# A change to a kernel

A Trainium2 kernel in raw Bass. Each change is traced through the code before it is run; then its result is given, and at the end why.

## The inputs

From the reference program:

~~~python
kernel_name = 'mk_flamingo_gated_d1_seqx_r4_4b00b1'
~~~

The reference program's inputs, by name, type and shape:

~~~text
x: float32 [8, 256, 512]
fside_S2_0: float32 [256]
ctx_2048: float32 [8, 256, 512]
g_xattn: float32 [1]
g_ffn: float32 [1]
L0_xattn_k: float32 [32, 512]
L0_ffn_router_w: float32 [512, 8]
L0_ffn_gate_w: float32 [8, 512, 1024]
L0_ffn_up_w: float32 [8, 512, 1024]
L0_ffn_down_w: float32 [8, 1024, 512]
~~~

## The kernel

This version passes the check below. Parts that the changes do not touch are left out, as marked.

~~~python
import concourse.bass as bass
from concourse import mybir
from contextlib import ExitStack
def flamingo_layer_kernel(
    nc: bass.Bass,
    x_rows: bass.AP,
    ctx_cols: bass.AP,
    skip: bass.AP,
    g_xattn: bass.AP,
    g_ffn: bass.AP,
    k: bass.AP,
    router_w: bass.AP,
    gate_w: bass.AP,
    up_w: bass.AP,
    down_w: bass.AP,
    out: bass.AP,
):
    f32 = mybir.dt.float32
    f32r = mybir.dt.float32r
    i32 = mybir.dt.int32
    ALU = mybir.AluOpType
    ACT = mybir.ActivationFunctionType
    AX = mybir.AxisListType.X
    P = 128
    G, _, L = x_rows.shape
    H = k.shape[0]
    J = 8
    NB = P // (2 * J)
    LB = L // P
    COL = NB * J * J
    E, _, I = gate_w.shape
    IB = I // P
    TILES = G + E - 1
    EPS = 1e-5
    KPAD = P + L
    CH = 4
    CW = LB * I // CH
    MW = CH * CW
    kpad = nc.dram_tensor("kpad", [H, KPAD], f32)
    strips = nc.dram_tensor("strips", [H, P, L], f32)
    x2_dram = nc.dram_tensor("x2_dram", [G, P, L], f32)
    xn2_dram = nc.dram_tensor("xn2_dram", [G, P, L], f32)
    sorted_x = nc.dram_tensor("sorted_x", [TILES * P, L], f32)
    sorted_y = nc.dram_tensor("sorted_y", [TILES * P, L], f32)
    base = (nc.sbuf_base + 31) // 32 * 32
    place = [base]
    def put(name, shape, dt=f32, at=None):
        size = 4
        for n in shape[1:]:
            size *= n
        size = (size + 31) // 32 * 32
        if at is None:
            at = place
        t = nc.alloc_sbuf_tensor_at(name, shape, dt, offset=at[0])
        at[0] += size
        return t
    ident = put("ident", [P, P])
    ones = put("ones", [P, P])
    upper = put("upper", [P, P])
    skip_b = put("skip_b", [P, G * 2 * J])
    router = put("router", [P, LB, E])
    e_minus = put("e_minus", [P, E])
    iota_e = put("iota_e", [P, E])
    bounds = put("bounds", [P, G])
# ... lines 65 to 68 left out
    pos = put("pos", [P, G], i32)
    tile_q = put("tile_q", [1, TILES], i32)
    load_e = put("load_e", [1, E], i32)
    end_q = put("end_q", [1, E], i32)
    mark_pool = put("mark_pool", [P, 1])
    mark_dve = put("mark_dve", [P, 1])
    stats = put("stats", [P, 6])
    mv1 = put("mv1", [P, 2])
# ... lines 77 to 80 left out
    ve2 = put("ve2", [P, 1])
    sd2 = put("sd2", [P, 1])
    rs2 = put("rs2", [P, 1])
    skip_w = put("skip_w", [P, LB * NB, 2])
    raw = put("raw", [P, CH, CW])
    gate_at = place[0]
    gate = put("gate", [P, 4 * MW], f32r)
    up_at = place[0]
    up = put("up", [P, 4 * MW], f32r)
    down_at = place[0]
    down_hi = put("down_hi", [P, MW], f32r)
    down_lo = put("down_lo", [P, MW], f32r)
    ffn_at = place[0]
    xs = put("xs", [P, L])
    xT_hi = put("xT_hi", [P, LB, P], f32r)
    xT_lo = put("xT_lo", [P, LB, P], f32r)
    silu = put("silu", [P, I])
    hid = put("hid", [P, I])
    hT_hi = put("hT_hi", [P, IB, P], f32r)
    hT_lo = put("hT_lo", [P, IB, P], f32r)
    ys = put("ys", [P, L])
    att = [gate_at]
    kv = put("kv", [P, 2, LB * COL], f32, att)
    kv_hi = put("kv_hi", [P, 2, 2, LB * COL], f32r, att)
    kv_lo = put("kv_lo", [P, 2, 2, LB * COL], f32r, att)
# ... lines 106 to 115 left out
    cT = put("cT", [P, 2, LB * P], f32, att)
    cK = put("cK", [P, 2, LB * P], f32, att)
    vc = put("vc", [P, LB * P], f32, att)
    zero = put("zero", [P, L], f32, att)
    rt = [ffn_at]
    xn_all = put("xn_all", [P, G, L], f32, [gate_at + 2 * MW * 4])
    best = put("best", [P, G], f32, rt)
    hot = put("hot", [P, G, E], f32, rt)
    cand = put("cand", [P, G, E], f32, rt)
# ... lines 125 to 139 left out
    last_q = put("last_q", [P, E], f32, rt)
    past = put("past", [P, TILES, E], f32, rt)
    tq_f = put("tq_f", [P, TILES], f32, rt)
    fin = [gate_at]
    y_all = put("y_all", [P, G, L], f32, fin)
    x2_all = put("x2_all", [P, G, L], f32, fin)
    ctx = ExitStack()
    with ctx:
        def sem(name):
            return ctx.enter_context(nc.semaphore(name))
        psum = [ctx.enter_context(nc.psum_tensor(f"bank{n}", [P, 512], f32)) for n in range(4)]
        pairs = [ctx.enter_context(nc.psum_tensor(f"pair{n}", [P, 1024], f32)) for n in range(2)]
# ... lines 152 to 156 left out
        s_const = sem("s_const")
        s_kzero = sem("s_kzero")
        s_kcopy = sem("s_kcopy")
        s_strip = [sem(f"s_strip{n}") for n in range(3)]
        s_zfill = sem("s_zfill")
# ... lines 162 to 170 left out
        s_wraw = [sem(f"s_wraw{n}") for n in range(CH)]
        s_whi = sem("s_whi")
# ... lines 173 to 188 left out
        s_add = sem("s_add")
# ... lines 190 to 200 left out
        def wait(eng, s, value):
            if isinstance(value, int) and value <= 0:
                return
            eng.wait_ge(s, value)
        def stages(eng, body):
            body(0, 0, 0)
            body(1, 1, 0)
            with eng.Fori(1, G // 2 - 1) as pair:
                body(2 * pair, 0, pair)
                body(2 * pair + 1, 1, pair)
            body(G - 2, 0, G // 2 - 1)
            body(G - 1, 1, G // 2 - 1)
        def blk(g, size=1):
            if isinstance(g, int):
                return slice(g * size, (g + 1) * size)
            return bass.ds(g * size, size)
        def known(g, test):
            return test(g) if isinstance(g, int) else True
        s_ready = [sem(f"s_ready_{n}") for n in ("gate", "up", "down")]
        def weight_chunk(kind, e, c):
            if kind < 2:
                w = gate_w if kind == 0 else up_w
                return w[blk(e), c * P:(c + 1) * P, :].rearrange("o p n -> (o p) n")
            rows = down_w[blk(e), 2 * c * P:(2 * c + 2) * P, :]
            return rows.rearrange("o (k p) n -> p (o k) n", p=P)
        def raw_chunk(kind, c):
            return raw[:, c, :] if kind < 2 else raw[:, c, :].rearrange("p (k n) -> p k n", k=2)
        GATE, UP, DOWN = range(3)
        def load_matrix(eng, kind, e, before=None, q_before=0):
            for c in range(CH):
                if before is not None:
                    eng.wait_ge(s_ready[before], q_before * CH + (c + 1))
                eng.dma_start(raw_chunk(kind, c), weight_chunk(kind, e, c)).then_inc(s_wraw[c], 16)
        def slot_parts(kind, slot, c):
            if kind == 2:
                return down_hi[:, c * CW:(c + 1) * CW], down_lo[:, c * CW:(c + 1) * CW]
            w = gate if kind == 0 else up
            o = slot * 2 * MW + c * CW
            return w[:, o:o + CW], w[:, o + MW:o + MW + CW]
        def split_matrix(eng, kind, slot, count):
            for c in range(CH):
                hi, lo = slot_parts(kind, slot, c)
                eng.wait_ge(s_wraw[c], (count + 1) * 16)
                nc.gpsimd.tensor_tensor(mark_pool[:, :], ones[:, 0:1], ones[:, 0:1], ALU.mult)
                nc.gpsimd.tensor_scalar(hi, raw[:, c, :], 1.0, 1.0, ALU.mult, ALU.mult).then_inc(s_whi, 1)
                eng.wait_ge(s_whi, count * CH + (c + 1))
                nc.gpsimd.tensor_tensor(lo, raw[:, c, :], hi.bitcast(f32), ALU.subtract).then_inc(s_ready[kind], 1)
        with nc.Block() as block:
            @block.sync
            def _(eng):
                def rows(dram, g):
                    return dram[blk(g), :, :].rearrange("o p n -> (o p) n")
                def load_x(g, u, n):
                    wait(eng, s_xn, g - 1)
                    eng.dma_start(x_in[:, u, :], rows(x_rows, g)).then_inc(s_x[u], 16)
                def load_cK(g, u):
                    wait(eng, s_kv, 2 * (g - 1))
                    wait(eng, s_skip, g - 1)
                    eng.dma_start(cK[:, u, :], rows(ctx_cols, g)).then_inc(s_cK[u], 16)
                def load_cT(g, u):
                    wait(eng, s_p, (g - 1) * 2 * LB)
                    wait(eng, s_skp, g - 1)
                    eng.dma_start(cT[:, u, :], rows(ctx_cols, g)).then_inc(s_c[u], 16)
                def strip_of(g):
                    return bass.AP(kpad, 2 * g * KPAD + P, [[KPAD, 2], [-1, P], [1, L]])
                STRIP_PARTS = [range(1), range(1, G // 2), range(G // 2, G)]
                def make_strips(part):
                    for a in STRIP_PARTS[part]:
                        eng.dma_start(strips[2 * a:2 * a + 2, :, :], strip_of(a)).then_inc(s_strip[part], 16)
# ... lines 270 to 276 left out
                def store_x2(g, u):
                    eng.wait_ge(s_x2, g + 1)
                    eng.dma_start(rows(x2_dram, g), x_res[:, u, :]).then_inc(s_x2st[u], 16)
                def store_xn2(g):
                    eng.wait_ge(s_xn2, g + 1)
                    eng.dma_start(rows(xn2_dram, g), xn2[:, :]).then_inc(s_xnst, 16)
                def stage(g, u, n):
# ... lines 284 to 295 left out
                    if isinstance(g, int) and g == 0:
                        make_strips(2)
                    if isinstance(g, int) and g == G - 2:
                        load_matrix(eng, GATE, 0)
                        for t in range(TILES):
                            eng.dma_start(sorted_x[t * P:(t + 1) * P, :], zero[:, :]).then_inc(s_zfill, 16)
                eng.dma_start(kpad[:, P:KPAD], k).then_inc(s_kcopy, 16)
                load_x(0, 0, 0)
                eng.wait_ge(s_const, 1)
                eng.dma_start(kpad[:, 0:P], zero[0:H, 0:P]).then_inc(s_kzero, 16)
                load_x(1, 1, 0)
                load_cK(0, 0)
                eng.wait_ge(s_kcopy, 16)
                eng.wait_ge(s_kzero, 16)
                make_strips(0)
                load_t(0)
                make_strips(1)
                eng.dma_start(tanh_x[:, :], bass.AP(g_xattn.tensor, 0, [[0, P], [1, 1]])).then_inc(s_small, 16)
                eng.dma_start(tanh_f[:, :], bass.AP(g_ffn.tensor, 0, [[0, P], [1, 1]])).then_inc(s_small, 16)
                eng.dma_start(skip_b[:, :], bass.AP(skip.tensor, 0, [[0, P], [1, G * 2 * J]])).then_inc(s_small, 16)
                eng.dma_start(router[:, :, :], router_w.rearrange("(b p) e -> p b e", p=P)).then_inc(s_small, 16)
                stages(eng, stage)
                for g in (G - 2, G - 1):
# ... lines 319 to 322 left out
                eng.wait_ge(s_xnst, 16 * G)
                eng.wait_ge(s_zfill, 16 * TILES)
            @block.gpsimd
            def _(eng):
                nc.gpsimd.memset(zero[:, :], 0.0).then_inc(s_const, 1)
                nc.gpsimd.memset(ident[:, :], 0.0).then_inc(s_const, 1)
                nc.gpsimd.memset(ones[:, :], 1.0).then_inc(s_const, 1)
                eng.wait_ge(s_const, 3)
                nc.gpsimd.affine_select(out=ident[:, :], in_=ident[:, :], compare_op=ALU.not_equal, fill=1.0,
                                        base=0, pattern=[[-1, P]], channel_multiplier=1).then_inc(s_const, 1)
                nc.gpsimd.affine_select(out=upper[:, :], in_=ones[:, :], compare_op=ALU.is_gt, fill=0.0,
                                        base=0, pattern=[[1, P]], channel_multiplier=-1).then_inc(s_const, 1)
                for t, base0, step in ((e_minus, 1 - E, 1), (iota_e, 0, 1), (bounds, 0, P), (iota_t, 0, 1)):
                    nc.gpsimd.iota(t[:, :], pattern=[[step, t.shape[1]]], base=base0, channel_multiplier=0,
                                   allow_small_or_imprecise_dtypes=True).then_inc(s_const, 1)
                def outer(g, u, n, hh):
                    h = 2 * g + hh
# ... lines 340 to 375 left out
                def before_conv(g, u, n):
                    outer(g, u, n, 0)
                    skip_first(g, u)
                    outer(g, u, n, 1)
# ... lines 380 to 392 left out
                def root1(g):
                    act.wait_ge(s_var1, g + 1)
                    nc.scalar.activation(sd1[:, :], ve1[:, :], ACT.Sqrt).then_inc(s_sd1, 1)
                def strip_hi(g, u):
                    act.wait_ge(s_t, 16 * (g + 1))
                    wait(act, s_y, (g - 1) * 2 * LB)
                    nc.scalar.activation(t_hi[:, u, :, :], t_raw[:, :, :], ACT.Copy).then_inc(s_thi, 1)
# ... lines 400 to 409 left out
                def logits_out(g):
                    act.wait_ge(s_log, g + 1)
                    nc.scalar.activation(logits[:, blk(g), :].rearrange("p o e -> p (o e)"), log_bank, ACT.Copy)\
                        .then_inc(s_logc, 1)
                def root2(g):
                    act.wait_ge(s_var2, g + 1)
                    nc.scalar.activation(sd2[:, :], ve2[:, :], ACT.Sqrt).then_inc(s_sd2, 1)
# ... lines 417 to 503 left out
                def ln2_first(g, u):
                    dve.wait_ge(s_x2, g + 1)
                    norm_first(x_res[:, u, :], mv2, ve2, s_var2, s_ln2, g)
                def ln2_last(g, u):
                    wait(dve, s_x2tr, g)
                    wait(dve, s_xnst, 16 * g)
                    norm_last(xn2[:, :], x_res[:, u, :], mv2, sd2, rs2, s_sd2, s_xn2, s_ln2, g)
# ... lines 511 to 553 left out
            def _(pe):
# ... lines 555 to 559 left out
                def v_in(g):
                    pe.wait_ge(s_xn, g + 1)
                    wait(pe, s_vT, g)
                    transposes(v_bank, xn, s_vtr)
                def conv(g, u, hh, blocks):
                    h = 2 * g + hh
                    for lb in blocks:
                        if lb == 0:
                            pe.wait_ge(s_klo, h + 1)
                            if hh == 0:
                                pe.wait_ge(s_tlo, g + 1)
                        wait(pe, s_p, (h - 1) * LB + lb + 1)
                        for mb in range(lb + 1):
                            d = lb - mb
                            for n, (t, v) in enumerate(((t_hi, kv_hi), (t_hi, kv_lo), (t_lo, kv_hi))):
                                last = nc.tensor.matmul(
                                    y_bank[lb][:, :], t[:, u, hh, d * P:(d + 1) * P],
                                    v[:, u, hh, mb * COL:(mb + 1) * COL],
                                    start=(mb == 0 and n == 0), stop=(mb == lb and n == 2))
                        last.then_inc(s_y, 1)
# ... lines 580 to 586 left out
                def sum_heads(g, u):
# ... lines 588 to 591 left out
                    for lb in range(LB):
                        for i in terms:
                            last = nc.tensor.matmul(att_bank[:, lb * P:(lb + 1) * P],
                                                    prod[:, u, i, lb * P:(lb + 1) * P], ident[:, :],
                                                    start=(i == 0), stop=(i == J), is_transpose=True)
                    last.then_inc(s_att, 1)
                def x2_in(g):
                    pe.wait_ge(s_xn2, g + 1)
                    wait(pe, s_xn2T, g)
                    transposes(x2T_bank, xn2, s_x2tr)
# ... lines 602 to 612 left out
                    if before:
                        x2_in(g - 1)
                    conv(g, u, 1, (3,))
                pe.wait_ge(s_const, 5)
                v_in(0)
                v_in(1)
                stages(pe, stage)
# ... lines 620 to 625 left out
        s_cnt = sem("s_cnt")
        s_pos = sem("s_pos")
        s_tab = sem("s_tab")
        s_scat = [sem(f"s_scat{n}") for n in range(G)]
        s_rt = sem("s_rt")
        with nc.Block() as block:
            @block.sync
            def _(eng):
                for n in range(4):
                    q = G // 4
                    eng.dma_start(xn_all[:, n * q:(n + 1) * q, :],
                                  xn2_dram[n * q:(n + 1) * q, :, :].rearrange("g p n -> p g n")).then_inc(s_xall[n], 16)
                load_matrix(eng, UP, 0, GATE, 0)
                load_matrix(eng, DOWN, 0, UP, 0)
            @block.scalar
            def _(act):
                for kind in (GATE, UP, DOWN):
                    for c in range(CH):
                        act.wait_ge(s_wraw[c], 16 * (kind + 1))
                        nc.scalar.activation(slot_parts(kind, 0, c)[0], raw[:, c, :], ACT.Copy).then_inc(s_whi, 1)
            @block.tensor
            def _(pe):
                pe.wait_ge(s_hot, 1)
                flat = hot[:, :, :].rearrange("p g e -> p (g e)")
                nc.tensor.matmul(psum[0][:, 0:G * E], upper[:, :], flat, start=True, stop=True)
                nc.tensor.matmul(psum[1][:, 0:G * E], ones[:, :], flat, start=True, stop=True).then_inc(s_cnt, 1)
            @block.vector
            def _(dve):
                done = [0]
                def step(instruction):
                    done[0] += 1
                    instruction.then_inc(s_rt, 1)
                    dve.wait_ge(s_rt, done[0])
                V = nc.vector
# ... lines 660 to 718 left out
                V.tensor_copy(load_e[:, :], sel_e[0:1, :])
                V.tensor_copy(end_q[:, :], sel_end[0:1, :])
                V.tensor_copy(tile_q[:, :], tq_f[0:1, :]).then_inc(s_tab, 1)
                for kind in (GATE, UP, DOWN):
                    for c in range(CH):
                        hi, lo = slot_parts(kind, 0, c)
                        dve.wait_ge(s_whi, kind * CH + c + 1)
                        V.tensor_tensor(lo, raw[:, c, :], hi.bitcast(f32), ALU.subtract).then_inc(s_ready[kind], 1)
            @block.gpsimd
            def _(eng):
                eng.wait_ge(s_pos, 1)
                for g in range(G):
                    if g % (G // 4) == 0:
                        eng.wait_ge(s_xall[g // (G // 4)], 16)
                    nc.gpsimd.indirect_dma_start(
                        out=sorted_x[:, :], out_offset=bass.IndirectOffsetOnAxis(ap=pos[:, g:g + 1], axis=0),
                        in_=xn_all[:, g, :], in_offset=None).then_inc(s_scat[g], 16)
                for g in range(G):
                    eng.wait_ge(s_scat[g], 16)
        gate_bank = pairs[0]
        up_bank = pairs[1]
        x_bank, out_bank = psum[0], psum[1]
        h_bank = psum[2:4]
        s_xs = sem("s_xs")
        s_xtr = sem("s_xtr")
        s_xhi = sem("s_xhi")
        s_xlo = sem("s_xlo")
        s_gate = sem("s_gate")
        s_up = sem("s_up")
        s_down = sem("s_down")
        s_silu = sem("s_silu")
        s_hid = sem("s_hid")
        s_htr = sem("s_htr")
        s_hhi = sem("s_hhi")
        s_hlo = sem("s_hlo")
        s_ys = sem("s_ys")
        s_yst = sem("s_yst")
        FIRST = 5
        def tiles(eng, body):
            body(0)
            with eng.Fori(1, TILES - 1) as t:
                body(t)
            body(TILES - 1)
        with nc.Block() as block:
            @block.sync
            def _(eng):
                def expert(q):
                    return eng.value_load(load_e[0:1, blk(q)], min_val=0, max_val=E - 1)
                second_e = expert(1)
                load_matrix(eng, GATE, second_e, DOWN, 0)
                load_matrix(eng, UP, second_e, GATE, 1)
                def load_three(q, before, q_before):
                    ahead = expert(q + 2)
                    load_matrix(eng, GATE, ahead, before, q_before)
                    load_matrix(eng, UP, ahead, GATE, q + 2)
                    load_matrix(eng, DOWN, expert(q + 1), UP, q + 2)
                load_three(0, UP, 1)
                with eng.Fori(1, E - 2) as q:
                    load_three(q, DOWN, q)
                load_matrix(eng, DOWN, expert(E - 1), DOWN, E - 2)
            @block.gpsimd
            def _(eng):
                split_matrix(eng, GATE, 1, 3)
                split_matrix(eng, UP, 1, 4)
                with eng.Fori(0, E // 2 - 1) as pair:
                    for u in range(2):
                        q = 2 * pair + u
                        end = eng.value_load(end_q[0:1, blk(q)], min_val=1, max_val=TILES)
                        eng.wait_ge(s_gate, end)
                        split_matrix(eng, GATE, u, 3 * q + FIRST)
                        eng.wait_ge(s_up, end)
                        split_matrix(eng, UP, u, 3 * q + (FIRST + 1))
                        eng.wait_ge(s_down, end)
                        split_matrix(eng, DOWN, 0, 3 * q + (FIRST + 2))
                end = eng.value_load(end_q[0:1, E - 2:E - 1], min_val=1, max_val=TILES)
                eng.wait_ge(s_down, end)
                split_matrix(eng, DOWN, 0, 3 * E - 1)
            @block.scalar
            def _(act):
                def load(t):
                    act.dma_start(xs[:, :], sorted_x[blk(t, P), :]).then_inc(s_xs, 16)
                def high_x(t):
                    act.wait_ge(s_xtr, t + 1)
                    nc.scalar.activation(xT_hi[:, :, :].rearrange("p b t -> p (b t)"), x_bank[:, :], ACT.Copy)\
                        .then_inc(s_xhi, 1)
                def out_tile(t):
                    act.wait_ge(s_down, t + 1)
                    wait(act, s_yst, 16 * t)
                    nc.scalar.activation(ys[:, :], out_bank[:, :], ACT.Copy, scale=tanh_f[:, 0:1]).then_inc(s_ys, 1)
                    act.wait_ge(s_ys, t + 1)
                    act.dma_start(sorted_y[blk(t, P), :], ys[:, :]).then_inc(s_yst, 16)
                def tile(t):
                    act.wait_ge(s_gate, t + 1)
                    wait(act, s_hid, t)
                    nc.scalar.activation(silu[:, :], gate_bank[:, :], ACT.Silu).then_inc(s_silu, 1)
                    if known(t, lambda t: t < TILES - 1):
                        high_x(t + 1)
                    if known(t, lambda t: t < TILES - 2):
                        load(t + 2)
                    if known(t, lambda t: t > 0):
                        out_tile(t - 1)
                    act.wait_ge(s_htr, t + 1)
                    for n in range(2):
                        last = nc.scalar.activation(
                            hT_hi[:, n * LB:(n + 1) * LB, :].rearrange("p b t -> p (b t)"), h_bank[n][:, :], ACT.Copy)
                    last.then_inc(s_hhi, 1)
                load(0)
                high_x(0)
                load(1)
                tile(0)
                with act.Fori(1, TILES - 2) as t:
                    tile(t)
                tile(TILES - 2)
                tile(TILES - 1)
                out_tile(TILES - 1)
                act.wait_ge(s_yst, 16 * TILES)
            @block.vector
            def _(dve):
                def low_x(t):
                    dve.wait_ge(s_xhi, t + 1)
                    nc.vector.tensor_tensor(xT_lo[:, :, :].rearrange("p b t -> p (b t)"), x_bank[:, :],
                                            xT_hi[:, :, :].rearrange("p b t -> p (b t)").bitcast(f32),
                                            ALU.subtract).then_inc(s_xlo, 1)
                def tile(t):
                    dve.wait_ge(s_silu, t + 1)
                    dve.wait_ge(s_up, t + 1)
                    wait(dve, s_htr, t)
                    nc.vector.tensor_tensor(hid[:, :], up_bank[:, :], silu[:, :], ALU.mult).then_inc(s_hid, 1)
                    if known(t, lambda t: t < TILES - 1):
                        low_x(t + 1)
                    dve.wait_ge(s_hhi, t + 1)
                    for n in range(2):
                        last = nc.vector.tensor_tensor(
                            hT_lo[:, n * LB:(n + 1) * LB, :].rearrange("p b t -> p (b t)"), h_bank[n][:, :],
                            hT_hi[:, n * LB:(n + 1) * LB, :].rearrange("p b t -> p (b t)").bitcast(f32),
                            ALU.subtract)
                    last.then_inc(s_hlo, 1)
                low_x(0)
                tiles(dve, tile)
            @block.tensor
            def _(pe):
                def expert_of(t):
                    return pe.value_load(tile_q[0:1, blk(t)], min_val=0, max_val=E - 1)
                def x_in_array(t):
                    pe.wait_ge(s_xs, 16 * (t + 1))
                    wait(pe, s_xlo, t)
                    for b in range(LB):
                        last = nc.tensor.transpose(x_bank[:, b * P:(b + 1) * P], xs[:, b * P:(b + 1) * P],
                                                   ident[:, :])
                    last.then_inc(s_xtr, 1)
                def project(bank, weights, slot, done):
                    for half in range(I // 512):
                        for b in range(LB):
                            hi = slot * (2 * MW) + (b * I + half * 512)
                            lo = slot * (2 * MW) + (MW + b * I + half * 512)
                            for n, (a, o) in enumerate(((xT_hi, hi), (xT_hi, lo), (xT_lo, hi))):
                                last = nc.tensor.matmul(bank[:, half * 512:(half + 1) * 512], a[:, b, :],
                                                        weights[:, bass.ds(o, 512)],
                                                        start=(b == 0 and n == 0), stop=(b == LB - 1 and n == 2))
                    last.then_inc(done, 1)
                def down(t):
                    q = expert_of(t)
                    pe.wait_ge(s_hlo, t + 1)
                    wait(pe, s_ys, t)
                    for b in range(IB):
                        if b % 2 == 0:
                            pe.wait_ge(s_ready[DOWN], q * CH + (b // 2 + 1))
                        for n, (a, w) in enumerate(((hT_hi, down_hi), (hT_hi, down_lo), (hT_lo, down_hi))):
                            last = nc.tensor.matmul(out_bank[:, :], a[:, b, :], w[:, b * 512:(b + 1) * 512],
                                                    start=(b == 0 and n == 0), stop=(b == IB - 1 and n == 2))
                    last.then_inc(s_down, 1)
                def tile(t):
                    q = expert_of(t)
                    slot = q % 2
                    pe.wait_ge(s_xlo, t + 1)
                    wait(pe, s_silu, t)
                    pe.wait_ge(s_ready[GATE], (q + 1) * CH)
                    project(gate_bank, gate, slot, s_gate)
                    wait(pe, s_hid, t)
                    pe.wait_ge(s_ready[UP], (q + 1) * CH)
                    project(up_bank, up, slot, s_up)
                    if known(t, lambda t: t < TILES - 1):
                        x_in_array(t + 1)
                    if known(t, lambda t: t > 0):
                        down(t - 1)
                    pe.wait_ge(s_hid, t + 1)
                    wait(pe, s_hlo, t)
                    for b in range(IB):
                        last = nc.tensor.transpose(h_bank[b // LB][:, (b % LB) * P:(b % LB + 1) * P],
                                                   hid[:, b * P:(b + 1) * P], ident[:, :])
                    last.then_inc(s_htr, 1)
                x_in_array(0)
                tiles(pe, tile)
                down(TILES - 1)
        s_x2in = [sem(f"s_x2in{n}") for n in range(4)]
        s_back = [sem(f"s_back{n}") for n in range(G)]
        s_sum = sem("s_sum")
        s_out = sem("s_out")
        with nc.Block() as block:
            @block.gpsimd
            def _(eng):
                for g in range(G):
                    nc.gpsimd.indirect_dma_start(
                        out=y_all[:, g, :], out_offset=None, in_=sorted_y[:, :],
                        in_offset=bass.IndirectOffsetOnAxis(ap=pos[:, g:g + 1], axis=0)).then_inc(s_back[g], 16)
            @block.sync
            def _(eng):
                q = G // 4
                for n in range(4):
                    eng.dma_start(x2_all[:, n * q:(n + 1) * q, :],
                                  x2_dram[n * q:(n + 1) * q, :, :].rearrange("g p n -> p g n")).then_inc(s_x2in[n], 16)
                for g in range(G):
                    eng.wait_ge(s_sum, g + 1)
                    eng.dma_start(out[g, :, :], y_all[:, g, :]).then_inc(s_out, 16)
                eng.wait_ge(s_out, 16 * G)
            @block.vector
            def _(dve):
                for g in range(G):
                    if g % (G // 4) == 0:
                        dve.wait_ge(s_x2in[g // (G // 4)], 16)
                    dve.wait_ge(s_back[g], 16)
                    nc.vector.tensor_tensor(y_all[:, g, :], y_all[:, g, :], x2_all[:, g, :], ALU.add)\
                        .then_inc(s_sum, 1)
_NAMES = {
    "x_rows": "x", "ctx_cols": "ctx_2048", "skip": "fside_S2_0", "g_xattn": "g_xattn", "g_ffn": "g_ffn",
    "k": "L0_xattn_k", "router_w": "L0_ffn_router_w", "gate_w": "L0_ffn_gate_w", "up_w": "L0_ffn_up_w",
    "down_w": "L0_ffn_down_w",
}
def kernel(**inputs):
# ... lines 948 to 953 left out
    def by_group(a):
        a = np.asarray(a).reshape(nb, groups, 16, length).transpose(1, 0, 2, 3)
        return a.reshape(groups, nb * 16, length)
# ... lines 957 to 962 left out
    for name, a in arrays.items():
        arrays[name] = a = np.ascontiguousarray(a)
        args.append(nc.dram_tensor(name, a.shape, mb.dt.from_np(a.dtype), kind="ExternalInput").ap())
    args.append(nc.dram_tensor("out", arrays["x_rows"].shape, mb.dt.float32, kind="ExternalOutput").ap())
    flamingo_layer_kernel(nc, *args)
    got = run_bass_kernel_spmd(nc, [arrays], core_ids=[0]).results[0]["out"]
    return got.reshape(groups, nb, 16, length).transpose(1, 0, 2, 3).reshape(nb, d, length)
~~~

## The check

Each version is built for the chip and then run in the instruction-level simulator with its race detector on. The run must end, and the outputs must be finite and agree with the reference within bounds. A version can fail by a data race, a semaphore race, a deadlock, NaN or inf, wrong values, a read of memory that it has not written, or a refusal by the build. The simulator fills memory that was never written with NaN and refuses most reads of bytes that still belong to an earlier tile.

## Change 1, to the kernel above

~~~diff
--- before.py
+++ after.py
@@ -32,6 +32,7 @@
     IB = I // P
     TILES = G + E - 1
     EPS = 1e-5
+    NOBODY = 2 * G * P
     KPAD = P + L
     CH = 4
     CW = LB * I // CH
@@ -40,8 +41,7 @@
     strips = nc.dram_tensor("strips", [H, P, L], f32)
     x2_dram = nc.dram_tensor("x2_dram", [G, P, L], f32)
     xn2_dram = nc.dram_tensor("xn2_dram", [G, P, L], f32)
-    sorted_x = nc.dram_tensor("sorted_x", [TILES * P, L], f32)
-    sorted_y = nc.dram_tensor("sorted_y", [TILES * P, L], f32)
+    sorted_x = nc.dram_tensor("sorted_x", [TILES * P, L + 1], f32)
     base = (nc.sbuf_base + 31) // 32 * 32
     place = [base]
     def put(name, shape, dt=f32, at=None):
@@ -57,8 +57,6 @@
     ident = put("ident", [P, P])
     ones = put("ones", [P, P])
     upper = put("upper", [P, P])
-    skip_b = put("skip_b", [P, G * 2 * J])
-    router = put("router", [P, LB, E])
     e_minus = put("e_minus", [P, E])
     iota_e = put("iota_e", [P, E])
     bounds = put("bounds", [P, G])
@@ -81,24 +79,29 @@
     ve2 = put("ve2", [P, 1])
     sd2 = put("sd2", [P, 1])
     rs2 = put("rs2", [P, 1])
-    skip_w = put("skip_w", [P, LB * NB, 2])
     raw = put("raw", [P, CH, CW])
     gate_at = place[0]
     gate = put("gate", [P, 4 * MW], f32r)
+    place[0] += 4 * G
     up_at = place[0]
     up = put("up", [P, 4 * MW], f32r)
     down_at = place[0]
     down_hi = put("down_hi", [P, MW], f32r)
     down_lo = put("down_lo", [P, MW], f32r)
     ffn_at = place[0]
-    xs = put("xs", [P, L])
+    xs = put("xs", [P, L + 1])
+    xT_raw = put("xT_raw", [P, LB * P])
     xT_hi = put("xT_hi", [P, LB, P], f32r)
     xT_lo = put("xT_lo", [P, LB, P], f32r)
-    silu = put("silu", [P, I])
     hid = put("hid", [P, I])
+    mid = put("mid", [P, I])
     hT_hi = put("hT_hi", [P, IB, P], f32r)
     hT_lo = put("hT_lo", [P, IB, P], f32r)
     ys = put("ys", [P, L])
+    x2s = put("x2s", [P, L])
+    id_next = put("id_next", [P, 1])
+    id_held = put("id_held", [P, 1])
+    id_rows = put("id_rows", [P, 1], i32)
     att = [gate_at]
     kv = put("kv", [P, 2, LB * COL], f32, att)
     kv_hi = put("kv_hi", [P, 2, 2, LB * COL], f32r, att)
@@ -116,9 +119,12 @@
     cT = put("cT", [P, 2, LB * P], f32, att)
     cK = put("cK", [P, 2, LB * P], f32, att)
     vc = put("vc", [P, LB * P], f32, att)
-    zero = put("zero", [P, L], f32, att)
+    skip_b = put("skip_b", [P, G * 2 * J], f32, att)
+    skip_w = put("skip_w", [P, LB * NB, 2], f32, att)
+    router = put("router", [P, LB, E], f32, att)
+    fill = put("fill", [P, L + 1], f32, att)
     rt = [ffn_at]
-    xn_all = put("xn_all", [P, G, L], f32, [gate_at + 2 * MW * 4])
+    xn_all = put("xn_all", [P, G, L + 1], f32, [gate_at + 2 * MW * 4])
     best = put("best", [P, G], f32, rt)
     hot = put("hot", [P, G, E], f32, rt)
     cand = put("cand", [P, G, E], f32, rt)
@@ -140,9 +146,6 @@
     last_q = put("last_q", [P, E], f32, rt)
     past = put("past", [P, TILES, E], f32, rt)
     tq_f = put("tq_f", [P, TILES], f32, rt)
-    fin = [gate_at]
-    y_all = put("y_all", [P, G, L], f32, fin)
-    x2_all = put("x2_all", [P, G, L], f32, fin)
     ctx = ExitStack()
     with ctx:
         def sem(name):
@@ -237,14 +240,6 @@
             w = gate if kind == 0 else up
             o = slot * 2 * MW + c * CW
             return w[:, o:o + CW], w[:, o + MW:o + MW + CW]
-        def split_matrix(eng, kind, slot, count):
-            for c in range(CH):
-                hi, lo = slot_parts(kind, slot, c)
-                eng.wait_ge(s_wraw[c], (count + 1) * 16)
-                nc.gpsimd.tensor_tensor(mark_pool[:, :], ones[:, 0:1], ones[:, 0:1], ALU.mult)
-                nc.gpsimd.tensor_scalar(hi, raw[:, c, :], 1.0, 1.0, ALU.mult, ALU.mult).then_inc(s_whi, 1)
-                eng.wait_ge(s_whi, count * CH + (c + 1))
-                nc.gpsimd.tensor_tensor(lo, raw[:, c, :], hi.bitcast(f32), ALU.subtract).then_inc(s_ready[kind], 1)
         with nc.Block() as block:
             @block.sync
             def _(eng):
@@ -296,13 +291,14 @@
                     if isinstance(g, int) and g == 0:
                         make_strips(2)
                     if isinstance(g, int) and g == G - 2:
+                        eng.wait_ge(s_const, 2)
                         load_matrix(eng, GATE, 0)
                         for t in range(TILES):
-                            eng.dma_start(sorted_x[t * P:(t + 1) * P, :], zero[:, :]).then_inc(s_zfill, 16)
+                            eng.dma_start(sorted_x[t * P:(t + 1) * P, :], fill[:, :]).then_inc(s_zfill, 16)
                 eng.dma_start(kpad[:, P:KPAD], k).then_inc(s_kcopy, 16)
                 load_x(0, 0, 0)
                 eng.wait_ge(s_const, 1)
-                eng.dma_start(kpad[:, 0:P], zero[0:H, 0:P]).then_inc(s_kzero, 16)
+                eng.dma_start(kpad[:, 0:P], fill[0:H, 0:P]).then_inc(s_kzero, 16)
                 load_x(1, 1, 0)
                 load_cK(0, 0)
                 eng.wait_ge(s_kcopy, 16)
@@ -324,10 +320,11 @@
                 eng.wait_ge(s_zfill, 16 * TILES)
             @block.gpsimd
             def _(eng):
-                nc.gpsimd.memset(zero[:, :], 0.0).then_inc(s_const, 1)
+                nc.gpsimd.memset(fill[:, 0:L], 0.0).then_inc(s_const, 1)
+                nc.gpsimd.memset(fill[:, L:L + 1], float(NOBODY)).then_inc(s_const, 1)
                 nc.gpsimd.memset(ident[:, :], 0.0).then_inc(s_const, 1)
                 nc.gpsimd.memset(ones[:, :], 1.0).then_inc(s_const, 1)
-                eng.wait_ge(s_const, 3)
+                eng.wait_ge(s_const, 4)
                 nc.gpsimd.affine_select(out=ident[:, :], in_=ident[:, :], compare_op=ALU.not_equal, fill=1.0,
                                         base=0, pattern=[[-1, P]], channel_multiplier=1).then_inc(s_const, 1)
                 nc.gpsimd.affine_select(out=upper[:, :], in_=ones[:, :], compare_op=ALU.is_gt, fill=0.0,
@@ -613,7 +610,7 @@
                     if before:
                         x2_in(g - 1)
                     conv(g, u, 1, (3,))
-                pe.wait_ge(s_const, 5)
+                pe.wait_ge(s_const, 6)
                 v_in(0)
                 v_in(1)
                 stages(pe, stage)
@@ -626,6 +623,7 @@
         s_cnt = sem("s_cnt")
         s_pos = sem("s_pos")
         s_tab = sem("s_tab")
+        s_num = sem("s_num")
         s_scat = [sem(f"s_scat{n}") for n in range(G)]
         s_rt = sem("s_rt")
         with nc.Block() as block:
@@ -633,13 +631,13 @@
             def _(eng):
                 for n in range(4):
                     q = G // 4
-                    eng.dma_start(xn_all[:, n * q:(n + 1) * q, :],
+                    eng.dma_start(xn_all[:, n * q:(n + 1) * q, 0:L],
                                   xn2_dram[n * q:(n + 1) * q, :, :].rearrange("g p n -> p g n")).then_inc(s_xall[n], 16)
                 load_matrix(eng, UP, 0, GATE, 0)
                 load_matrix(eng, DOWN, 0, UP, 0)
             @block.scalar
             def _(act):
-                for kind in (GATE, UP, DOWN):
+                for kind in (GATE, UP):
                     for c in range(CH):
                         act.wait_ge(s_wraw[c], 16 * (kind + 1))
                         nc.scalar.activation(slot_parts(kind, 0, c)[0], raw[:, c, :], ACT.Copy).then_inc(s_whi, 1)
@@ -719,13 +717,16 @@
                 V.tensor_copy(load_e[:, :], sel_e[0:1, :])
                 V.tensor_copy(end_q[:, :], sel_end[0:1, :])
                 V.tensor_copy(tile_q[:, :], tq_f[0:1, :]).then_inc(s_tab, 1)
-                for kind in (GATE, UP, DOWN):
+                for kind in (GATE, UP):
                     for c in range(CH):
                         hi, lo = slot_parts(kind, 0, c)
                         dve.wait_ge(s_whi, kind * CH + c + 1)
                         V.tensor_tensor(lo, raw[:, c, :], hi.bitcast(f32), ALU.subtract).then_inc(s_ready[kind], 1)
             @block.gpsimd
             def _(eng):
+                nc.gpsimd.iota(xn_all[:, :, L:L + 1], pattern=[[P, G]], base=0, channel_multiplier=1,
+                               allow_small_or_imprecise_dtypes=True).then_inc(s_num, 1)
+                eng.wait_ge(s_num, 1)
                 eng.wait_ge(s_pos, 1)
                 for g in range(G):
                     if g % (G // 4) == 0:
@@ -741,24 +742,34 @@
         h_bank = psum[2:4]
         s_xs = sem("s_xs")
         s_xtr = sem("s_xtr")
-        s_xhi = sem("s_xhi")
+        s_xT = sem("s_xT")
         s_xlo = sem("s_xlo")
         s_gate = sem("s_gate")
         s_up = sem("s_up")
         s_down = sem("s_down")
         s_silu = sem("s_silu")
+        s_upc = sem("s_upc")
         s_hid = sem("s_hid")
         s_htr = sem("s_htr")
-        s_hhi = sem("s_hhi")
+        s_hT = sem("s_hT")
         s_hlo = sem("s_hlo")
         s_ys = sem("s_ys")
-        s_yst = sem("s_yst")
+        s_next = sem("s_next")
+        s_held = sem("s_held")
+        s_ids = sem("s_ids")
+        s_clean = sem("s_clean")
+        s_x2s = sem("s_x2s")
+        s_add = sem("s_add_y")
+        s_out = sem("s_out")
         FIRST = 5
         def tiles(eng, body):
             body(0)
-            with eng.Fori(1, TILES - 1) as t:
+            with eng.Fori(1, TILES - 2) as t:
                 body(t)
+            body(TILES - 2)
             body(TILES - 1)
+        def flat(t):
+            return t[:, :, :].rearrange("p b t -> p (b t)")
         with nc.Block() as block:
             @block.sync
             def _(eng):
@@ -776,92 +787,127 @@
                 with eng.Fori(1, E - 2) as q:
                     load_three(q, DOWN, q)
                 load_matrix(eng, DOWN, expert(E - 1), DOWN, E - 2)
-            @block.gpsimd
-            def _(eng):
-                split_matrix(eng, GATE, 1, 3)
-                split_matrix(eng, UP, 1, 4)
-                with eng.Fori(0, E // 2 - 1) as pair:
+            @block.vector
+            def _(dve):
+                def split_matrix(kind, slot, count):
+                    for c in range(CH):
+                        hi, lo = slot_parts(kind, slot, c)
+                        dve.wait_ge(s_wraw[c], (count + 1) * 16)
+                        nc.vector.tensor_copy(hi, raw[:, c, :]).then_inc(s_whi, 1)
+                        dve.wait_ge(s_whi, count * CH + (c + 1))
+                        nc.vector.tensor_tensor(lo, raw[:, c, :], hi.bitcast(f32), ALU.subtract)\
+                            .then_inc(s_ready[kind], 1)
+                split_matrix(DOWN, 0, 2)
+                split_matrix(GATE, 1, 3)
+                split_matrix(UP, 1, 4)
+                with dve.Fori(0, E // 2 - 1) as pair:
                     for u in range(2):
                         q = 2 * pair + u
-                        end = eng.value_load(end_q[0:1, blk(q)], min_val=1, max_val=TILES)
-                        eng.wait_ge(s_gate, end)
-                        split_matrix(eng, GATE, u, 3 * q + FIRST)
-                        eng.wait_ge(s_up, end)
-                        split_matrix(eng, UP, u, 3 * q + (FIRST + 1))
-                        eng.wait_ge(s_down, end)
-                        split_matrix(eng, DOWN, 0, 3 * q + (FIRST + 2))
-                end = eng.value_load(end_q[0:1, E - 2:E - 1], min_val=1, max_val=TILES)
-                eng.wait_ge(s_down, end)
-                split_matrix(eng, DOWN, 0, 3 * E - 1)
+                        end = dve.value_load(end_q[0:1, blk(q)], min_val=1, max_val=TILES)
+                        dve.wait_ge(s_gate, end)
+                        split_matrix(GATE, u, 3 * q + FIRST)
+                        dve.wait_ge(s_up, end)
+                        split_matrix(UP, u, 3 * q + (FIRST + 1))
+                        dve.wait_ge(s_down, end)
+                        split_matrix(DOWN, 0, 3 * q + (FIRST + 2))
+                end = dve.value_load(end_q[0:1, E - 2:E - 1], min_val=1, max_val=TILES)
+                dve.wait_ge(s_down, end)
+                split_matrix(DOWN, 0, 3 * E - 1)
             @block.scalar
             def _(act):
                 def load(t):
                     act.dma_start(xs[:, :], sorted_x[blk(t, P), :]).then_inc(s_xs, 16)
-                def high_x(t):
+                def x_parts(t):
                     act.wait_ge(s_xtr, t + 1)
-                    nc.scalar.activation(xT_hi[:, :, :].rearrange("p b t -> p (b t)"), x_bank[:, :], ACT.Copy)\
-                        .then_inc(s_xhi, 1)
+                    nc.scalar.activation(flat(xT_hi), x_bank[:, :], ACT.Copy)
+                    wait(act, s_xlo, t)
+                    nc.scalar.activation(xT_raw[:, :], x_bank[:, :], ACT.Copy).then_inc(s_xT, 1)
                 def out_tile(t):
                     act.wait_ge(s_down, t + 1)
-                    wait(act, s_yst, 16 * t)
+                    wait(act, s_out, 16 * t)
                     nc.scalar.activation(ys[:, :], out_bank[:, :], ACT.Copy, scale=tanh_f[:, 0:1]).then_inc(s_ys, 1)
-                    act.wait_ge(s_ys, t + 1)
-                    act.dma_start(sorted_y[blk(t, P), :], ys[:, :]).then_inc(s_yst, 16)
                 def tile(t):
                     act.wait_ge(s_gate, t + 1)
-                    wait(act, s_hid, t)
-                    nc.scalar.activation(silu[:, :], gate_bank[:, :], ACT.Silu).then_inc(s_silu, 1)
+                    nc.scalar.activation(hid[:, :], gate_bank[:, :], ACT.Silu).then_inc(s_silu, 1)
+                    act.wait_ge(s_up, t + 1)
+                    wait(act, s_hlo, t)
+                    nc.scalar.activation(mid[:, :], up_bank[:, :], ACT.Copy).then_inc(s_upc, 1)
                     if known(t, lambda t: t < TILES - 1):
-                        high_x(t + 1)
-                    if known(t, lambda t: t < TILES - 2):
-                        load(t + 2)
+                        x_parts(t + 1)
                     if known(t, lambda t: t > 0):
                         out_tile(t - 1)
+                    if known(t, lambda t: t < TILES - 2):
+                        act.wait_ge(s_next, t + 2)
+                        load(t + 2)
                     act.wait_ge(s_htr, t + 1)
+                    act.wait_ge(s_hid, t + 1)
                     for n in range(2):
-                        last = nc.scalar.activation(
-                            hT_hi[:, n * LB:(n + 1) * LB, :].rearrange("p b t -> p (b t)"), h_bank[n][:, :], ACT.Copy)
-                    last.then_inc(s_hhi, 1)
+                        nc.scalar.activation(hT_hi[:, n * LB:(n + 1) * LB, :].rearrange("p b t -> p (b t)"),
+                                             h_bank[n][:, :], ACT.Copy)
+                    for n in range(2):
+                        last = nc.scalar.activation(mid[:, n * 512:(n + 1) * 512], h_bank[n][:, :], ACT.Copy)
+                    last.then_inc(s_hT, 1)
                 load(0)
-                high_x(0)
+                x_parts(0)
+                act.wait_ge(s_next, 1)
                 load(1)
-                tile(0)
-                with act.Fori(1, TILES - 2) as t:
-                    tile(t)
-                tile(TILES - 2)
-                tile(TILES - 1)
+                tiles(act, tile)
                 out_tile(TILES - 1)
-                act.wait_ge(s_yst, 16 * TILES)
-            @block.vector
-            def _(dve):
+            @block.gpsimd
+            def _(eng):
+                one = ones[:, 0:1]
+                def after(*waits):
+                    for s, value in waits:
+                        wait(eng, s, value)
+                    nc.gpsimd.tensor_tensor(mark_pool[:, :], one, one, ALU.mult)
                 def low_x(t):
-                    dve.wait_ge(s_xhi, t + 1)
-                    nc.vector.tensor_tensor(xT_lo[:, :, :].rearrange("p b t -> p (b t)"), x_bank[:, :],
-                                            xT_hi[:, :, :].rearrange("p b t -> p (b t)").bitcast(f32),
-                                            ALU.subtract).then_inc(s_xlo, 1)
+                    eng.wait_ge(s_xT, t + 1)
+                    nc.gpsimd.tensor_tensor(flat(xT_lo), xT_raw[:, :], flat(xT_hi).bitcast(f32), ALU.subtract)\
+                        .then_inc(s_xlo, 1)
+                    nc.gpsimd.tensor_tensor(id_next[:, :], xs[:, L:L + 1], one, ALU.mult).then_inc(s_next, 1)
+                def out_rows(t):
+                    eng.wait_ge(s_ys, t + 1)
+                    eng.wait_ge(s_x2s, 16 * (t + 1))
+                    nc.gpsimd.tensor_tensor(ys[:, :], ys[:, :], x2s[:, :], ALU.add).then_inc(s_add, 1)
+                    after((s_add, t + 1))
+                    nc.gpsimd.indirect_dma_start(
+                        out=out.rearrange("g p n -> (g p) n"),
+                        out_offset=bass.IndirectOffsetOnAxis(ap=id_rows[:, 0:1], axis=0),
+                        in_=ys[:, :], in_offset=None, bounds_check=G * P - 1, oob_is_err=False).then_inc(s_out, 16)
                 def tile(t):
-                    dve.wait_ge(s_silu, t + 1)
-                    dve.wait_ge(s_up, t + 1)
-                    wait(dve, s_htr, t)
-                    nc.vector.tensor_tensor(hid[:, :], up_bank[:, :], silu[:, :], ALU.mult).then_inc(s_hid, 1)
+                    eng.wait_ge(s_next, t + 1)
+                    nc.gpsimd.tensor_tensor(id_held[:, :], id_next[:, :], one, ALU.mult).then_inc(s_held, 1)
+                    eng.wait_ge(s_silu, t + 1)
+                    eng.wait_ge(s_upc, t + 1)
+                    nc.gpsimd.tensor_tensor(hid[:, :], hid[:, :], mid[:, :], ALU.mult).then_inc(s_hid, 1)
                     if known(t, lambda t: t < TILES - 1):
                         low_x(t + 1)
-                    dve.wait_ge(s_hhi, t + 1)
-                    for n in range(2):
-                        last = nc.vector.tensor_tensor(
-                            hT_lo[:, n * LB:(n + 1) * LB, :].rearrange("p b t -> p (b t)"), h_bank[n][:, :],
-                            hT_hi[:, n * LB:(n + 1) * LB, :].rearrange("p b t -> p (b t)").bitcast(f32),
-                            ALU.subtract)
-                    last.then_inc(s_hlo, 1)
+                    if known(t, lambda t: t > 0):
+                        out_rows(t - 1)
+                    eng.wait_ge(s_hT, t + 1)
+                    nc.gpsimd.tensor_tensor(flat(hT_lo), mid[:, :], flat(hT_hi).bitcast(f32), ALU.subtract)\
+                        .then_inc(s_hlo, 1)
+                    eng.wait_ge(s_held, t + 1)
+                    wait(eng, s_out, 16 * t)
+                    nc.gpsimd.tensor_tensor(id_rows[:, :], id_held[:, :], one, ALU.mult).then_inc(s_ids, 1)
+                    after((s_ids, t + 1))
+                    nc.gpsimd.indirect_dma_start(
+                        out=x2s[:, :], out_offset=None, in_=x2_dram[:, :, :].rearrange("g p n -> (g p) n"),
+                        in_offset=bass.IndirectOffsetOnAxis(ap=id_rows[:, 0:1], axis=0),
+                        bounds_check=G * P - 1, oob_is_err=False).then_inc(s_x2s, 16)
+                nc.gpsimd.memset(x2s[:, :], 0.0).then_inc(s_clean, 1)
+                eng.wait_ge(s_clean, 1)
                 low_x(0)
-                tiles(dve, tile)
+                tiles(eng, tile)
+                out_rows(TILES - 1)
+                eng.wait_ge(s_out, 16 * TILES)
             @block.tensor
             def _(pe):
                 def expert_of(t):
                     return pe.value_load(tile_q[0:1, blk(t)], min_val=0, max_val=E - 1)
                 def x_in_array(t):
                     pe.wait_ge(s_xs, 16 * (t + 1))
-                    wait(pe, s_xlo, t)
+                    wait(pe, s_xT, t)
                     for b in range(LB):
                         last = nc.tensor.transpose(x_bank[:, b * P:(b + 1) * P], xs[:, b * P:(b + 1) * P],
                                                    ident[:, :])
@@ -894,7 +940,7 @@
                     wait(pe, s_silu, t)
                     pe.wait_ge(s_ready[GATE], (q + 1) * CH)
                     project(gate_bank, gate, slot, s_gate)
-                    wait(pe, s_hid, t)
+                    wait(pe, s_upc, t)
                     pe.wait_ge(s_ready[UP], (q + 1) * CH)
                     project(up_bank, up, slot, s_up)
                     if known(t, lambda t: t < TILES - 1):
@@ -902,7 +948,7 @@
                     if known(t, lambda t: t > 0):
                         down(t - 1)
                     pe.wait_ge(s_hid, t + 1)
-                    wait(pe, s_hlo, t)
+                    wait(pe, s_hT, t)
                     for b in range(IB):
                         last = nc.tensor.transpose(h_bank[b // LB][:, (b % LB) * P:(b % LB + 1) * P],
                                                    hid[:, b * P:(b + 1) * P], ident[:, :])
@@ -910,35 +956,6 @@
                 x_in_array(0)
                 tiles(pe, tile)
                 down(TILES - 1)
-        s_x2in = [sem(f"s_x2in{n}") for n in range(4)]
-        s_back = [sem(f"s_back{n}") for n in range(G)]
-        s_sum = sem("s_sum")
-        s_out = sem("s_out")
-        with nc.Block() as block:
-            @block.gpsimd
-            def _(eng):
-                for g in range(G):
-                    nc.gpsimd.indirect_dma_start(
-                        out=y_all[:, g, :], out_offset=None, in_=sorted_y[:, :],
-                        in_offset=bass.IndirectOffsetOnAxis(ap=pos[:, g:g + 1], axis=0)).then_inc(s_back[g], 16)
-            @block.sync
-            def _(eng):
-                q = G // 4
-                for n in range(4):
-                    eng.dma_start(x2_all[:, n * q:(n + 1) * q, :],
-                                  x2_dram[n * q:(n + 1) * q, :, :].rearrange("g p n -> p g n")).then_inc(s_x2in[n], 16)
-                for g in range(G):
-                    eng.wait_ge(s_sum, g + 1)
-                    eng.dma_start(out[g, :, :], y_all[:, g, :]).then_inc(s_out, 16)
-                eng.wait_ge(s_out, 16 * G)
-            @block.vector
-            def _(dve):
-                for g in range(G):
-                    if g % (G // 4) == 0:
-                        dve.wait_ge(s_x2in[g // (G // 4)], 16)
-                    dve.wait_ge(s_back[g], 16)
-                    nc.vector.tensor_tensor(y_all[:, g, :], y_all[:, g, :], x2_all[:, g, :], ALU.add)\
-                        .then_inc(s_sum, 1)
 _NAMES = {
     "x_rows": "x", "ctx_cols": "ctx_2048", "skip": "fside_S2_0", "g_xattn": "g_xattn", "g_ffn": "g_ffn",
     "k": "L0_xattn_k", "router_w": "L0_ffn_router_w", "gate_w": "L0_ffn_gate_w", "up_w": "L0_ffn_up_w",
~~~

### Trace

1. The diff, in order.
   - NOBODY = 2\*G\*P is new. sorted_x becomes [TILES\*P, L+1] and sorted_y is gone.
   - skip_b, router and skip_w move to the att region. A gap of 4\*G bytes follows gate.
   - xs is one column wider. xT_raw, mid, x2s, id_next, id_held and id_rows are new; silu is gone. zero becomes fill [P, L+1]. xn_all is one column wider. y_all and x2_all are gone.
   - s_const gets one more increment; three waits on it change or appear.
   - Block 2: an iota fills column L of xn_all, and the DOWN split leaves the block.
   - Block 3: splits move to Vector, the middle work moves to GpSimd, ACT evacuates all banks, out is scattered by row id, and the last block is removed.

2. Sizes. The constants fit L=512, LB=4, I=1024, MW=4096, and probably G=16, E=8, TILES=23. xn_all starts at gate_at+32768 and takes 16\*513\*4 = 32832 bytes, ending at gate_at+65600. up_at = gate_at + 65536 + 64 = gate_at+65600. UP slot 0, written in block 2, does not touch it; GATE slot 0 ends at +32768. The gap closes this exactly.

3. Space, in bytes. raw 16384, gate 65536, gap 64, up 65536, down 32768 make 180288. The ffn part is 2080+2048+2048+2048+4096+4096+4096+4096+4096+2048+2048+96; since xT_hi and xT_lo are 2048 each and hT_hi and hT_lo 4096 each, it comes to 28800 after correct grouping (2080 + 2048 + 4096 + 4096 + 4096 + 8192 + 2048 + 2048 + 96). The sum is 209088. The small tensors at the front make about 2912, if the left-out declarations are logits, iota_t, the tanh scalars and statistics. Total about 212000, against 212992 usable by the Trainium skill's SBUF page. About 990 bytes remain for `nc.sbuf_base`. It fits if that base is small; moving skip_b (1024) to att is what makes it fit. The att total cannot be formed, since parts are left out.

4. s_const. Increments are now fill zeros 1, fill id 2, ident 3, ones 4, then the selects 5 and 6. The wait of 4 precedes the selects; PE waits 6 for ident. The kpad DMA reads only columns 0:P and waits 1. The sorted_x fill waits 2. All agree.

5. Does the iota race with the xn_all loads? It writes column L, the DMAs write 0:L. The bytes are disjoint, and the scatter waits s_num and s_xall. Its output is [P, G, 1] with pattern [[P, G]]: G elements both ways. Whether the builder objects to the trailing 1 is not shown. The value g\*P+p is the row in both x2_dram and out.

6. Weight counts. Block 2 raises s_whi to 8. `split_matrix(DOWN, 0, 2)` waits s_wraw at 48, then s_whi at 9 to 12. The DOWN DMA may be in flight over the block end, but the 48 covers it. GATE of the second expert waits s_ready[DOWN] at c+1 before it overwrites raw. FIRST=5 follows counts 3 and 4, and q=0 takes 5, 6, 7 in the order of load_three(0). The last is 3E-1 = 23, after q=E-3 with 3q+7 = 3E-2. Slot reuse waits s_gate, s_up or s_down at end. The Vector tensor_copy writes an f32r tile, so the remainder is taken from the stored value.

7. x path, tile 0: load(0), transposes, s_xtr=1, ACT writes xT_hi and xT_raw, s_xT=1, GpSimd writes xT_lo and id_next. load(1) waits s_next 1 and follows s_xtr 1, so both readers of xs are done. Could `x_parts(t+1)` overwrite xT_hi before low_x(t) has read it, as the write precedes the s_xlo wait? ACT has passed s_up t+1, and PE waited s_xlo t+1 before that projection. That also ends PE's reads of xT_hi. xT_lo is rewritten only after s_xT t+2, behind the same wait. x_bank is guarded by s_xT.

8. hid and mid. Silu(t) into hid follows ACT's s_htr t wait of the previous tile. up_bank goes to mid after s_hlo t, when the old mid has been read. GpSimd multiplies after s_silu and s_upc. ACT overwrites mid with h_bank only after s_hid t+1. hT_hi(t) is written after out_tile(t-1), whose s_down t ends down(t-1). hT_lo follows s_hT. Of ACT's four copies only the last increments; the Trainium skill gives ScalarE as a strict FIFO, so it finishes last.

9. PSUM. gate_bank is rewritten after s_silu t, up_bank after s_upc t, h_bank after s_hT t, out_bank after s_ys t. Each names ACT's last read, and Vector no longer touches PSUM here. No conflict.

10. Ids. id_held(t) copies id_next after s_next t+1, before low_x(t+1) replaces it; each partition stays on its own Q7 core. id_rows(t) waits s_held t+1 and s_out 16\*t, so the scatter of t-1 has finished with ids, and the add before it with x2s. The x2s gather waits s_ids. out_rows(t) waits s_x2s 16(t+1) and s_add. ys(t) is written after s_out 16\*t. One DMA per semaphore is in flight.

11. Padding rows. Their id is 4096, above G\*P-1 = 2047, so both indirect DMAs skip them. x2s is cleared first and waited on by s_clean, so skipped partitions hold finite data. Valid destinations are unique and cover all G\*P rows.

12. Deadlock, middle trip t=5. PE: gate, up, x_in_array(6) needs load(6), issued in ACT tile 4. ACT: silu, s_hlo 5 (GpSimd tile 4), x_parts(6), out_tile(4) needs s_down 5 and s_out 64, which is out_rows(3) in GpSimd tile 4. GpSimd: hid, low_x(6), out_rows(4) on s_ys 5, then s_hT 6. PE transposes need s_hid 6. No cycle. Last trips: TILES-2 is static, loads nothing and still runs x_parts(TILES-1); the final out_tile needs s_out 16(TILES-1), given by out_rows(TILES-2) in GpSimd's last tile.

13. Names. The second s_add is a new semaphore "s_add_y", bound after block 1 is built. flat in block 2 is local to its function.

14. Forecast: the version should pass. The riskiest new access is the reuse of id_rows and x2s, closed by `wait(eng, s_out, 16 * t)`. What remains is a refusal over the near-full SBUF or the iota shape.

Verdict before the run: it passes the check (chance of passing: 77 in 100).

### Result

The version was refused by the build.

~~~text
AssertionError: tensor_tensor on nc.gpsimd: an integer mult needs in0, in1 and out of one dtype, got dt.float32, dt.float32 and dt.int32 (neuron-cc: NCC_EBIR028 "Integer TensorTensor operation mult requires matching dtypes for all operands"); convert first, or use nc.vector.tensor_tensor
  line 856, in flamingo_layer_kernel: @block.gpsimd
  line 901, in _: tiles(eng, tile)
  line 766, in tiles: body(0)
  line 892, in tile: nc.gpsimd.tensor_tensor(id_rows[:, :], id_held[:, :], one, ALU.mult).then_inc(s_ids, 1)
~~~

## Trying a fix

The build stops at line 892, in the first tile body. `id_held` and `one` are float32 by the default of `put`, while `id_rows` is declared `i32`. So `tensor_tensor(id_rows, id_held, one, ALU.mult)` writes an integer product of two floats, and an integer `tensor_tensor` mult on GpSimd needs one dtype for all three operands. Change 1 added this line to turn the row id into a DMA index. The repair must keep the float column and the int32 index, and convert between them with a one-input instruction on the same engine, so that the waits on `s_held`, `s_out` and `s_ids` keep their meaning. A GpSimd `tensor_copy` does that. Moving it to Vector would put it among the weight splits. The other printed GpSimd `tensor_tensor` calls have no integer operand.

~~~diff
--- before.py
+++ after.py
@@ -890,5 +890,5 @@
                     eng.wait_ge(s_held, t + 1)
                     wait(eng, s_out, 16 * t)
-                    nc.gpsimd.tensor_tensor(id_rows[:, :], id_held[:, :], one, ALU.mult).then_inc(s_ids, 1)
+                    nc.gpsimd.tensor_copy(id_rows[:, :], id_held[:, :]).then_inc(s_ids, 1)
                     after((s_ids, t + 1))
                     nc.gpsimd.indirect_dma_start(
~~~

The copy has one float32 input and an int32 output, so the rule on matching operands no longer applies. The ids are whole numbers up to 4096 and convert exactly. Engine, order and increments stay, and no tensor is added, so counts and space do not move. The build had already got past the allocations and the iota. The risk is in what it had not reached: the two bounded indirect DMAs and the races of the new block. A pass is likelier. Chance of passing: 76 in 100.

The patched version failed with a data race.

~~~text
RaceCondition: Single-core race (core 0)
WRITE(id_next_89) without proper synchronization with prior op READ(id_next_89) which is Pool instruction #148, but this WRITE is only synchronized with Pool instructions through #147.
Prior Instruction I-2918 :  PL TensorTensor wait:S[s_next]>=1 out=[dt.float32@id_held_90_set:[[1, 128], [1, 1]]] in=[dt.float32@id_next_89_set:[[1, 128], [1, 1]], dt.float32@ones_50_set:[[128, 128], [1, 1]]] op=AluOpType.mult  update:S[s_held]++1
Current Instruction I-2924 :  PL TensorTensor out=[dt.float32@id_next_89_set:[[1, 128], [1, 1]]] in=[dt.float32@xs_79_set+512:[[513, 128], [1, 1]], dt.float32@ones_50_set:[[128, 128], [1, 1]]] op=AluOpType.mult  update:S[s_next]++1
~~~

### A second try, on top of the first

The first fault is gone: the build accepts the copy, and the run now shows a race that the refusal hid. I-2918 is the write of `id_held` in `tile(0)`, reading `id_next`, waiting `s_next` at 1 and raising `s_held`. I-2924 is the next write of `id_next`, in `low_x(1)`. Before it Pool waits only `s_xT` at 2. ACT raises that without ever having waited for `s_held`, so Pool is known complete only through #147, while the read is #148. The wait on `s_held` stands in `tile` near its end, too late. Program order on Pool does not close this. The repair is a wait for `s_held` at t inside `low_x(t)`, directly before `id_next` is replaced. Other rewrites by Pool already follow such a count: `id_held` follows `s_ids`, `xT_lo` follows `s_next`, `hT_lo` follows `s_hlo` through `s_hT`.

~~~diff
--- before.py
+++ after.py
@@ -865,4 +865,5 @@
                     nc.gpsimd.tensor_tensor(flat(xT_lo), xT_raw[:, :], flat(xT_hi).bitcast(f32), ALU.subtract)\
                         .then_inc(s_xlo, 1)
+                    wait(eng, s_held, t)
                     nc.gpsimd.tensor_tensor(id_next[:, :], xs[:, L:L + 1], one, ALU.mult).then_inc(s_next, 1)
                 def out_rows(t):
~~~

`low_x(t + 1)` now waits `s_held` at t + 1, which the copy at the head of the same `tile(t)` supplies, so the read is complete before the write. `low_x(0)` gets zero and waits for nothing. The increment comes earlier on the same engine, so no cycle arises and no count changes. The later parts of the block, above all the bounded gather and scatter with skipped rows, may still hide a fault, but a pass is likelier. Chance of passing: 74 in 100.

The patched version passed the check.

The run confirms both hunks together under the check, not on a chip. The copy cures the refused build and the wait cures the race that the check reported. Given up is the overlap of the `id_next` rewrite with the copy into `id_held`. "Before it Pool waits only `s_xT` at 2" is false: Pool also waits `s_silu` and `s_upc` at 1 in between, and neither covers the read. "Program order on Pool does not close this" holds for the check alone. By the Trainium skill's GPSIMD page a core starts an instruction only after its share of the one before, and both instructions cover the same partitions from partition 0. So on this read and write the wait only quiets the check, while the `tensor_copy` cures the refusal. The passing run asks for no other change.

## Why change 1 failed

On GpSimd an integer `tensor_tensor` multiply takes one dtype for both inputs and the output; the builder enforces this rule here and quotes it as the compiler's. Before the change no GpSimd arithmetic filled an index: `pos` came ready from the routing block.

The race has its own rule: the check orders a Pool write after an earlier Pool read only through a semaphore that Pool has waited on or an explicit drain. Before the change Pool kept no ids in this block.

On a chip. The build refuses this version, so no program exists and nothing reaches a chip.

The trace in hindsight. Step 10 went wrong. It followed `id_rows(t)` through `s_held`, `s_out` and `s_ids`, but took for granted that the multiply filling it was legal. Step 1 listed `id_rows` without its `i32`. Laying the declaration beside the f32 `id_held` and `ones` shows the mixed dtype, the only such case among the new GpSimd multiplies by `one`.

Step 14 did leave room for a refusal, but over SBUF space or the iota shape. Both were already built when the error came, so neither was the cause.

Step 10 also closed the rewrite of `id_next` on each core's own order. The check does not accept that order, as the first try's run showed; the patched version has a wait there.

Step 3 first lists one 4096 too many; its regrouped sum of 28800 is right.

To carry over. When a change adds a `tensor_tensor` on `nc.gpsimd` that writes an integer tile, compare the declared dtypes of both inputs and the output. The message requires one dtype for an integer mult, so a multiply by an f32 one cannot serve as the conversion, while the `tensor_copy` of the patched version does. Then ask, for each Pool rewrite, which wait covers Pool's own earlier read.
